# A change to a kernel

A Trainium2 kernel in Tile. Each change is traced through the code before it is run; then its result is given, and at the end why.

## The inputs

From the reference program:

~~~python
kernel_name = 'mk_decoder_preln_d1_seqx_r4_9ad3fe'
~~~

The reference program's inputs, by name, type and shape:

~~~text
x: float32 [16, 128, 256]
ctx_1024: float32 [16, 128, 256]
L0_attn_latent_w: float32 [256, 72]
L0_attn_latent_b: float32 [72]
L0_attn_Wd_w: float32 [16, 256, 72]
L0_attn_Wd_b: float32 [16, 72]
L0_attn_out_w: float32 [1152, 256]
L0_attn_out_b: float32 [256]
L0_xattn_w: float32 [1, 1, 256]
L0_xattn_u: float32 [1, 1, 256]
L0_ffn_router_w: float32 [8, 256]
L0_ffn_w_gate: float32 [8, 512, 256]
L0_ffn_w_up: float32 [8, 512, 256]
L0_ffn_w_down: float32 [8, 256, 512]
~~~

## The kernel

This version passes the check below.

~~~python
from contextlib import ExitStack
import concourse.bass as bass
import concourse.tile as tile
from concourse import mybir
from concourse.bass import ts
from concourse.masks import make_identity
from concourse._compat import with_exitstack
F32 = mybir.dt.float32
BF16 = mybir.dt.bfloat16
I32 = mybir.dt.int32
AF = mybir.ActivationFunctionType
ALU = mybir.AluOpType
AX = mybir.AxisListType
PSUM = bass.MemoryType.PSUM
DRAM = bass.MemoryType.DRAM
P = 128
B = 16
T = 128
N = B * T
C = 256
NC = C // P
H = 16
L = 72
E = 8
F = 512
NF = F // P
GB = 2
NG = B // GB
GT = GB * T
HG = 4
NHG = H // HG
NU = B * NHG
UG = GB * NHG
NP = H // 2
LB = P - L
LR = L - LB
RB = 4
EPS = 1e-5
JITTER2 = 0.02
NEG = -3.0e38
WU0 = NC * F
WD0 = 2 * NC * F
WE = 2 * NC * F + NF * C
AHEAD = 3
LW = 4
FIRST_B = 12
S1 = (2 * FIRST_B * T - E * (P - 1) + P - 1) // P
S3 = 8
assert S1 + S3 <= (2 * N - E * (P - 1) + P - 1) // P
S2 = (2 * N + E * (P - 1)) // P - S1 - S3
NS = S1 + S2 + S3
SLOT0 = NU + 2
TILES = [[0], [1], [2], [3], [NP], [4], [5, 6], [7]]
TILES_1 = [[], [], [0], [1], [2, 3], [NP, 4], [5, 6], [7]]
@with_exitstack
def decoder_kernel(
    ctx: ExitStack,
    tc: tile.TileContext,
    x: bass.AP,
    cx: bass.AP,
    latw: bass.AP,
    latb: bass.AP,
    latb_c: bass.AP,
    wq: bass.AP,
    bq: bass.AP,
    outw: bass.AP,
    outb: bass.AP,
    dec: bass.AP,
    bonus: bass.AP,
    rw: bass.AP,
    wg: bass.AP,
    wu: bass.AP,
    wd: bass.AP,
    out: bass.AP,
):
    nc = tc.nc
    const = ctx.enter_context(tc.tile_pool(name="const", bufs=1))
    xpool = ctx.enter_context(tc.tile_pool(name="xpool", bufs=7))
    small = ctx.enter_context(tc.tile_pool(name="small", bufs=4))
    rows_p = ctx.enter_context(tc.tile_pool(name="rows", bufs=2))
    xr_p = ctx.enter_context(tc.tile_pool(name="xr", bufs=AHEAD + 1))
    rp = ctx.enter_context(tc.tile_pool(name="rp", bufs=1))
    late = ctx.enter_context(tc.tile_pool(name="late", bufs=2))
    psum = ctx.enter_context(tc.tile_pool(name="psum", bufs=2, space=PSUM))
    dram = ctx.enter_context(tc.tile_pool(name="dram", bufs=1, space=DRAM))
    st = ctx.enter_context(ExitStack())
    wpool = st.enter_context(tc.tile_pool(name="wpool", bufs=1))
    qpool = st.enter_context(tc.tile_pool(name="qpool", bufs=5))
    gpool = st.enter_context(tc.tile_pool(name="gpool", bufs=2))
    wk = st.enter_context(tc.tile_pool(name="wk", bufs=2))
    xn2 = dram.tile([N, C], F32, tag="xn2", name="xn2")
    lists = dram.tile([E * N + P, LW], I32, tag="lists", name="lists")
    acc = dram.tile([N + P, C], F32, tag="acc", name="acc")
    out2 = out.rearrange("b t c -> (b t) c")
    ctx.enter_context(tc.manual_schedule())
    def bank(tag, name, bufs=2):
        return psum.tile([P, 512], F32, tag=tag, name=name, bufs=bufs)
    xs, cxs = {}, {}
    def load_x(b):
        xt = xpool.tile([P, C], F32, tag="x", name=f"x_{b}")
        nc.sync.dma_start(xt, x[b])
        xs[b] = xt
    def load_ctx(b):
        t = late.tile([P, NC, T], F32, tag="cx", name=f"cx_{b}", bufs=2)
        nc.sync.dma_start(t, cx[b])
        cxs[b] = t
    load_x(0)
    xs[1] = xpool.tile([P, C], F32, tag="x", name="x_1")
    nc.scalar.dma_start(xs[1], x[1])
    latw_sb = const.tile([P, NC, L], F32, tag="latw", name="latw_sb")
    nc.scalar.dma_start(latw_sb, latw)
    bq_sb = const.tile([P, NP + 1], F32, tag="bq", name="bq_sb")
    bq2 = bq.rearrange("l (i o) -> l i o", o=2)
    nc.scalar.dma_start(bq_sb[0:L, 0:NP], bq2[:, :, 0])
    nc.scalar.dma_start(bq_sb[L:P, 0:NP], bq2[0:LB, :, 1])
    latb_c_sb = const.tile([L, 1], F32, tag="latbc", name="latb_c_sb")
    nc.scalar.dma_start(latb_c_sb, latb_c)
    nc.scalar.dma_start(
        bq_sb[:, NP : NP + 1], bq[LB:L].rearrange("r (i o) -> (r i) o", o=2)[:, 1:2]
    )
    wq_sb = wpool.tile([P, NC, NP, 2 * L], F32, tag="wq", name="wq_sb")
    for u in range(2):
        for c in range(NC):
            nc.sync.dma_start(
                wq_sb[:, c, ts(u, HG)],
                wq[:, c, ts(u, 2 * HG)].rearrange("p (i o) l -> p i (o l)", o=2),
            )
    for b in range(GB, 2 * GB):
        load_x(b)
    dec_sb = const.tile([P, NC], F32, tag="dec", name="dec_sb")
    nc.sync.dma_start(dec_sb, dec)
    u_sb = const.tile([P, NC], F32, tag="u", name="u_sb")
    nc.sync.dma_start(u_sb, bonus)
    load_ctx(0)
    outb_sb = const.tile([P, C], F32, tag="outb", name="outb_sb")
    nc.sync.dma_start(outb_sb, outb.to_broadcast([P, C]))
    rw_sb = const.tile([P, NC, E], F32, tag="rw", name="rw_sb")
    nc.sync.dma_start(rw_sb, rw)
    outw_sb = const.tile([P, NP + 1, C], F32, tag="outw", name="outw_sb")
    def load_outw():
        outw2 = outw.rearrange("l (i o) c -> l i o c", o=2)
        nc.sync.dma_start(outw_sb[0:L, 0:NP, :], outw2[:, :, 0, :])
        nc.sync.dma_start(outw_sb[L:P, 0:NP, :], outw2[0:LB, :, 1, :])
        nc.sync.dma_start(
            outw_sb[:, NP, :], outw[LB:L].rearrange("r (i o) c -> (r i) o c", o=2)[:, 1, :]
        )
    ident = const.tile([P, P], F32, tag="ident", name="ident")
    make_identity(nc, ident)
    mhalf = const.tile([P, GB], F32, tag="mhalf", name="mhalf")
    nc.gpsimd.memset(mhalf, -0.5)
    rev = const.tile([P, E], F32, tag="rev", name="rev")
    eid = const.tile([P, E], F32, tag="eid", name="eid")
    ebase = const.tile([P, E], F32, tag="ebase", name="ebase")
    before = const.tile([P, P], F32, tag="before", name="before")
    ones = const.tile([P, P], F32, tag="ones", name="ones")
    iotas = const.tile([P, max(S1, S2)], F32, tag="iotas", name="iotas")
    seg = const.tile([P, E], F32, tag="seg", name="seg")
    taken = const.tile([P, E], F32, tag="taken", name="taken")
    ewt = const.tile([P, NC, 2, T], F32, tag="ewt", name="ewt")
    ew = const.tile([P, NC], F32, tag="ew", name="ew")
    identb = wpool.tile([P, P], BF16, tag="identb", name="identb")
    maskb = wpool.tile([P, HG, T], BF16, tag="maskb", name="maskb")
    QL = N // P
    blank = const.tile([P, QL, LW], I32, tag="blank", name="blank")
    def masks():
        nc.gpsimd.tensor_copy(identb, ident)
        nc.gpsimd.memset(maskb, 0.0)
        nc.gpsimd.affine_select(
            out=maskb,
            in_=maskb,
            compare_op=ALU.is_ge,
            fill=NEG,
            base=0,
            pattern=[[0, HG], [-1, T]],
            channel_multiplier=1,
        )
    def decays():
        nc.scalar.activation(ew, dec_sb, AF.Exp)
        nc.gpsimd.memset(ewt, 1.0)
        nc.gpsimd.memset(ewt[:, :, :, 0:1], 0.0)
        nc.gpsimd.memset(ewt[:, :, :, T - 1 : T], 0.0)
        for c in range(NC):
            nc.gpsimd.tensor_scalar_mul(ewt[:, c], ewt[:, c], ew[:, c : c + 1])
    def constants():
        for t, step, base in ((rev, -1, E), (eid, 1, 0), (ebase, N, 0)):
            nc.gpsimd.iota(
                t,
                pattern=[[step, E]],
                base=base,
                channel_multiplier=0,
                allow_small_or_imprecise_dtypes=True,
            )
        nc.gpsimd.memset(before, 1.0)
        nc.gpsimd.affine_select(
            out=before,
            in_=before,
            compare_op=ALU.is_gt,
            fill=0.0,
            base=0,
            pattern=[[1, P]],
            channel_multiplier=-1,
        )
        nc.gpsimd.memset(ones, 1.0)
        nc.gpsimd.iota(
            iotas,
            pattern=[[1, max(S1, S2)]],
            base=0,
            channel_multiplier=0,
            allow_small_or_imprecise_dtypes=True,
        )
        nc.gpsimd.memset(seg, 1.0)
        nc.gpsimd.memset(taken, 0.0)
        nc.gpsimd.memset(blank, 0)
        place = blank[:, :, 1]
        nc.gpsimd.iota(place, pattern=[[1, QL]], base=0, channel_multiplier=QL)
        nc.vector.tensor_single_scalar(place, place, P - 1, ALU.bitwise_and)
        nc.vector.tensor_single_scalar(place, place, N, ALU.bitwise_or)
    def blanks():
        for e in range(E):
            nc.sync.dma_start(lists[ts(e, N), :].rearrange("(p q) w -> p q w", p=P), blank)
        nc.sync.dma_start(
            lists[E * N : E * N + P, :].rearrange("(p q) w -> p q w", q=QL), blank[0 : P // QL]
        )
    wall = const.tile([P, E, WE], F32, tag="wall", name="wall")
    def load_expert(e, k):
        if k == 0:
            nc.sync.dma_start(wall[:, e, 0:WU0], wg[e].rearrange("p c f -> p (c f)"))
        if k == 1:
            nc.sync.dma_start(wall[:, e, WU0:WD0], wu[e].rearrange("p c f -> p (c f)"))
        if k == 2:
            nc.sync.dma_start(wall[:, e, WD0:WE], wd[e].rearrange("p f c -> p (f c)"))
    def rstd_of(var, n, name):
        nc.vector.tensor_scalar_add(var, var, EPS)
        rs = small.tile([P, GB], F32, tag="rs", name=f"rs_{name}")
        nc.gpsimd.tensor_tensor(rs[:, :n], var, mhalf[:, :n], ALU.pow)
        return rs
    def stats(mv, src, name):
        bn = small.tile([P, 6], F32, tag="bn", name=f"bn_{name}")
        nc.vector.bn_stats(bn, src)
        nc.vector.bn_aggr(mv, bn)
    mva, rsa, xns, pxns, xnT, kvT, kvN, q, qrest = {}, {}, {}, {}, {}, {}, {}, {}, {}
    def group_stats(g):
        mva[g] = small.tile([P, GB, 2], F32, tag="mv4", name=f"mv4_{g}", bufs=2)
        for i in range(GB):
            stats(mva[g][:, i, :], xs[g * GB + i], f"a{g}_{i}")
        rsa[g] = rstd_of(mva[g][:, :, 1], GB, f"a{g}")
    def less_mean(mean, rs, n, name):
        nb = small.tile([P, GB], F32, tag="nb", name=f"nb_{name}")
        nc.vector.scalar_tensor_tensor(nb[:, :n], mean, -1.0, rs[:, :n], ALU.mult, ALU.mult)
        return nb
    def group_norm(g):
        mv, rs = mva.pop(g), rsa.pop(g)
        xns[g] = []
        nb = less_mean(mv[:, :, 0], rs, GB, f"a{g}") if g else None
        for i in range(GB):
            xt = xs[g * GB + i]
            xn = wk.tile([P, C], F32, tag="xn", name=f"xn_{g}_{i}")
            if g:
                nc.scalar.activation(
                    xn, xt, AF.Identity, bias=nb[:, i : i + 1], scale=rs[:, i : i + 1]
                )
            else:
                nc.vector.tensor_scalar(
                    xn, xt, mv[:, i, 0:1], rs[:, i : i + 1], ALU.subtract, ALU.mult
                )
            xns[g].append(xn)
    def group_bias(g):
        for i in range(GB):
            xt = xs[g * GB + i]
            nc.gpsimd.tensor_add(xt, xt, outb_sb)
    def group_turn(g):
        pxns[g] = bank("t", f"pxn_{g}").rearrange("p (i c t) -> p i c t", i=GB, c=NC)
        for i, xn in enumerate(xns.pop(g)):
            for c in range(NC):
                nc.tensor.transpose(pxns[g][:, i, c, :], xn[:, ts(c, P)], ident)
    def group_turned(g):
        nT = gpool.tile([P, NC, GT], F32, tag="xnT", name=f"xnT_{g}")
        nc.vector.tensor_copy(
            nT.rearrange("p c (i t) -> p i c t", i=GB), pxns.pop(g)
        )
        xnT[g] = nT
    pks = {}
    def group_latents(g):
        pk = bank("mm", f"pk_{g}")
        for c in range(NC):
            nc.tensor.matmul(
                pk[:L, :GT],
                latw_sb[:, c, :],
                xnT[g][:, c, :],
                start=(c == 0),
                stop=(c == NC - 1),
            )
        pks[g] = pk
    def group_latents_out(g):
        kT = gpool.tile([L, GT], F32, tag="kvT", name=f"kvT_{g}")
        nc.vector.tensor_scalar_add(kT, pks.pop(g)[:L, :GT], latb_c_sb)
        kvT[g] = kT
    def group_values(g):
        pn = bank("t", f"pn_{g}")
        for i in range(GB):
            nc.tensor.transpose(pn[:, ts(i, L)], kvT[g][:, ts(i, T)], ident[:L, :L])
        pks[g] = pn
    def group_values_out(g):
        kN = gpool.tile([P, GB * L], F32, tag="kvN", name=f"kvN_{g}")
        nc.vector.tensor_copy(kN, pks.pop(g)[:, : GB * L])
        kvN[g] = kN
    wqr_sb = wpool.tile([P, NC, LR, NP], F32, tag="wqr", name="wqr_sb")
    def query_tile(g, i):
        u, j = divmod(i, HG)
        if i == NP:
            qrest[g] = qpool.tile([P, GT], F32, tag="qr", name=f"qr_{g}", bufs=1)
            to = qrest[g]
            w = wqr_sb.rearrange("p c r i -> p c (r i)")
        else:
            if j == 0:
                q[g, 2 * u] = qpool.tile([P, HG, GT], F32, tag="q", name=f"q_{g}_{2 * u}")
            to = q[g, 2 * u][:, j, :]
            w = wq_sb[:, :, i, 0:P]
        pq = bank("mm", f"pq_{g}_{i}")
        for c in range(NC):
            nc.tensor.matmul(
                pq[:, :GT], w[:, c, :], xnT[g][:, c, :], start=(c == 0), stop=(c == NC - 1)
            )
        return pq, to
    def query_tile_out(g, i, pq, to):
        nc.scalar.activation(to, pq[:, :GT], AF.Identity, bias=bq_sb[:, i : i + 1], scale=0.25)
    qds = {}
    def rest_queries(g):
        qds[g] = dram.tile([P, GT], F32, tag="qd", name=f"qd_{g}", bufs=2)
        nc.sync.dma_start(qds[g], qrest[g])
    def odd_queries(g, u):
        qb = qpool.tile([L, HG, GT], F32, tag="q", name=f"q_{g}_{2 * u + 1}")
        nc.sync.dma_start(qb[0:LB], q[g, 2 * u][L:P])
        if g == 0:
            for j in range(HG):
                nc.sync.dma_start(qb[LB:L, j, :], qrest[g][u * HG + j : P : NP, :])
        else:
            qd = qds[g].rearrange("(r i) t -> r i t", i=NP)
            nc.sync.dma_start(qb[LB:L], qd[:, ts(u, HG), :])
        q[g, 2 * u + 1] = qb
    pss, probs, sums_of, pts, aTs, pys, yP, yds, pos = {}, {}, {}, {}, {}, {}, {}, {}, {}
    def scores(b, hg):
        g, i = divmod(b, GB)
        ps = bank("s", f"ps_{b}_{hg}").rearrange("p (j t) -> p j t", j=HG)
        nc.tensor.matmul(ps, identb, maskb, start=True, stop=False)
        for j in range(HG):
            nc.tensor.matmul(
                ps[:, j, :],
                q[g, hg][0:L, j, ts(i, T)],
                kvT[g][:, ts(i, T)],
                start=False,
                stop=(j == HG - 1),
            )
        pss[b, hg] = ps
    def maxima(b, hg):
        ps = pss[b, hg]
        nm = small.tile([P, HG], F32, tag="nm", name=f"nm_{b}_{hg}")
        nc.vector.tensor_reduce(nm, ps, AX.X, ALU.max, negate=True)
        sums_of[b, hg] = nm
    def exps(b, hg):
        ps, nm = pss.pop((b, hg)), sums_of[b, hg]
        pr = wk.tile([P, HG, T], F32, tag="pr", name=f"pr_{b}_{hg}", bufs=3)
        sums = small.tile([P, HG], F32, tag="sums", name=f"sums_{b}_{hg}")
        for j in range(HG):
            nc.scalar.activation(
                pr[:, j, :],
                ps[:, j, :],
                AF.Exp,
                bias=nm[:, j : j + 1],
                accum_out=sums[:, j : j + 1],
            )
        probs[b, hg], sums_of[b, hg] = pr, sums
    def normalize(b, hg):
        pr, sums = probs[b, hg], sums_of.pop((b, hg))
        rsum = small.tile([P, HG], F32, tag="rsum", name=f"rsum_{b}_{hg}")
        nc.vector.reciprocal(rsum, sums)
        nc.gpsimd.tensor_mul(pr, pr, rsum.unsqueeze(2).to_broadcast([P, HG, T]))
    def turn_probs(b, hg):
        pt = bank("t", f"pt_{b}_{hg}").rearrange("p (j t) -> p j t", j=HG)
        pr = probs.pop((b, hg))
        for j in range(HG):
            nc.tensor.transpose(pt[:, j, :], pr[:, j, :], ident)
        aT = wk.tile([P, HG, T], F32, tag="aT", name=f"aT_{b}_{hg}")
        nc.scalar.copy(aT, pt)
        aTs[b, hg] = aT
    def values(b, hg):
        g, i = divmod(b, GB)
        py = bank("y", f"py_{b}_{hg}", bufs=1).rearrange("p (j t) -> p j t", j=HG)
        nc.tensor.matmul(
            py[:L], kvN[g][:, ts(i, L)], aTs.pop((b, hg)), start=True, stop=True
        )
        pys[b, hg] = py
    def values_out(b, hg):
        py = pys.pop((b, hg))
        if hg == 0:
            yP[b] = late.tile([P, NP + 1, T], F32, tag="yP", name=f"yP_{b}")
            yds[b] = dram.tile([LR, NP, T], F32, tag="yd", name=f"yd_{b}", bufs=2)
        yp, u = yP[b], hg // 2
        if hg % 2 == 0:
            nc.scalar.copy(yp[0:L, ts(u, HG), :], py[:L])
        else:
            yb = late.tile([L, HG, T], F32, tag="yB", name=f"yB_{b}_{hg}", bufs=2)
            nc.scalar.copy(yb, py[:L])
            nc.sync.dma_start(yp[L:P, ts(u, HG), :], yb[0:LB])
            nc.sync.dma_start(yds[b][:, ts(u, HG), :], yb[LB:L])
    def rest_values(b):
        nc.sync.dma_start(yP[b][:, NP, :], yds.pop(b).rearrange("r i t -> (r i) t"))
    def project(b, tiles):
        if 0 in tiles:
            pos[b] = bank("o", f"po_{b}", bufs=1)
        for i in tiles:
            nc.tensor.matmul(
                pos[b][:, :C], yP[b][:, i, :], outw_sb[:, i, :], start=(i == 0), stop=(i == NP)
            )
    kvs, ss, bws, mvb, rsb, en, pws, mvc, rsc, rows = {}, {}, {}, {}, {}, {}, {}, {}, {}, {}
    def wkv_exps(b):
        v = cxs.pop(b)
        kv = late.tile([P, NC, 2, T], F32, tag="kv", name=f"kv_{b}", bufs=1)
        s = late.tile([P, NC, 2, T], F32, tag="S", name=f"S_{b}", bufs=2)
        nc.scalar.activation(kv[:, :, 1, :], v, AF.Exp)
        for c in range(NC):
            nc.scalar.activation(s[:, c, 1, :], v[:, c, :], AF.Exp, bias=u_sb[:, c : c + 1])
        nc.gpsimd.tensor_mul(kv[:, :, 0, :], kv[:, :, 1, :], v)
        nc.gpsimd.tensor_mul(s[:, :, 0, :], s[:, :, 1, :], v)
        kvs[b], ss[b] = kv, s
    decay = ewt.rearrange("p c a t -> p (c a t)")
    def wkv_back(b):
        bw = late.tile([P, NC * 2, T], F32, tag="bw", name=f"bw_{b}", bufs=1)
        nc.vector.tensor_tensor_scan(
            bw.rearrange("p r t -> p (r t)")[:, ::-1],
            decay[:, ::-1],
            kvs[b].rearrange("p c a t -> p (c a t)")[:, ::-1],
            0.0,
            ALU.mult,
            ALU.add,
        )
        bws[b] = bw
    def wkv_back_add(b):
        s, bw = ss[b].rearrange("p c a t -> p (c a) t"), bws.pop(b)
        nc.gpsimd.tensor_add(s[:, :, 0 : T - 1], s[:, :, 0 : T - 1], bw[:, :, 1:T])
    def wkv_forth(b):
        kv = kvs[b].rearrange("p c a t -> p (c a t)")
        nc.vector.tensor_tensor_scan(kv, decay, kv, 0.0, ALU.mult, ALU.add)
    def wkv_forth_add(b):
        s, kv = ss[b].rearrange("p c a t -> p (c a) t"), kvs.pop(b)
        fw = kv.rearrange("p c a t -> p (c a) t")
        nc.gpsimd.tensor_add(s[:, :, 1:T], s[:, :, 1:T], fw[:, :, 0 : T - 1])
    def residual(b):
        xt = xs[b]
        yP.pop(b)
        nc.vector.tensor_add(xt, pos.pop(b)[:, :C], xt)
        mvb[b] = small.tile([P, 2], F32, tag="mvb", name=f"mvb_{b}")
        stats(mvb[b], xt, f"b{b}")
        rsb[b] = rstd_of(mvb[b][:, 1:2], 1, f"b{b}")
    def receptance(b):
        t = small.tile([P, 2], F32, tag="nr", name=f"nr_{b}")
        nc.vector.tensor_scalar_mul(t[:, 0:1], rsb.pop(b)[:, 0:1], -1.0)
        nc.vector.scalar_tensor_tensor(
            t[:, 1:2], mvb.pop(b)[:, 0:1], -1.0, t[:, 0:1], ALU.mult, ALU.mult
        )
        rsb[b] = t
    def receptance_exp(b):
        t = rsb.pop(b)
        en[b] = late.tile([P, C], F32, tag="r", name=f"r_{b}", bufs=2)
        nc.scalar.activation(en[b], xs[b], AF.Exp, bias=t[:, 1:2], scale=t[:, 0:1])
    def wkv_turn(b):
        s = ss.pop(b)
        pw = bank("t", f"pw_{b}").rearrange("p (a c t) -> p a c t", a=2, c=NC)
        for a in (1, 0):
            for c in range(NC):
                nc.tensor.transpose(pw[:, a, c, :], s[:, c, a, :], ident)
        pws[b] = pw.rearrange("p a c t -> p a (c t)")
    def mix_1(b):
        nc.vector.scalar_tensor_tensor(en[b], en[b], 1.0, pws[b][:, 1, :], ALU.add, ALU.mult)
    def mix_2(b):
        r = en.pop(b)
        nc.vector.reciprocal(r, r)
        nc.vector.tensor_mul(r, pws.pop(b)[:, 0, :], r)
        nc.gpsimd.tensor_add(xs[b], xs[b], r)
    def store_sum(b):
        nc.sync.dma_start(acc[ts(b, T), :], xs[b])
    def mix_stats(b):
        mvc[b] = small.tile([P, 2], F32, tag="mvc", name=f"mvc_{b}")
        stats(mvc[b], xs[b], f"c{b}")
        rsc[b] = rstd_of(mvc[b][:, 1:2], 1, f"c{b}")
    def mix_shift(b):
        mvc[b] = less_mean(mvc[b][:, 0:1], rsc[b], 1, f"c{b}")
    def mix_row(b):
        n2 = rows_p.tile([P, C], F32, tag="row", name=f"row_{b}")
        nc.scalar.activation(
            n2, xs.pop(b), AF.Identity, bias=mvc.pop(b)[:, 0:1], scale=rsc.pop(b)[:, 0:1]
        )
        rows[b] = n2
    def store_row(b):
        nc.sync.dma_start(xn2[ts(b, T), :], rows.pop(b))
    lg, x2Ts, routes = {}, {}, {}
    def logits_turn(b):
        n2 = rows[b]
        pt = bank("t", f"px2_{b}")
        for c in range(NC):
            nc.tensor.transpose(pt[:, ts(c, T)], n2[:, ts(c, P)], ident)
        x2Ts[b] = pt
    def logits_turned(b):
        x2T = late.tile([P, NC, T], F32, tag="x2T", name=f"x2T_{b}", bufs=1)
        nc.vector.tensor_copy(x2T, x2Ts.pop(b)[:, : NC * T].rearrange("p (c t) -> p c t", c=NC))
        x2Ts[b] = x2T
    def logits(b):
        x2T = x2Ts.pop(b)
        pl = bank("mm", f"pl_{b}")
        for c in range(NC):
            nc.tensor.matmul(
                pl[:, :E], x2T[:, c, :], rw_sb[:, c, :], start=(c == 0), stop=(c == NC - 1)
            )
        x2Ts[b] = pl
    def pair(name, r):
        return small.tile([P, RB, 2, E], F32, tag=name, name=f"{name}_{r}", bufs=1)
    def logits_out(b):
        r, k = divmod(b, RB)
        if k == 0:
            lg[r] = pair("src", r)
        nc.vector.tensor_copy(lg[r][:, k, 0, :], x2Ts.pop(b)[:, :E])
    def route(r):
        src = lg.pop(r)
        logits = src[:, :, 0, :]
        def tok(name):
            return small.tile([P, RB, 2], F32, tag=name, name=f"{name}_{r}", bufs=1)
        def over(t):
            return t.unsqueeze(2).to_broadcast([P, RB, E])
        revb = rev.unsqueeze(1).to_broadcast([P, RB, E])
        oh, d, kp = pair("oh", r), pair("d", r), pair("kp", r)
        m, first, g = tok("m"), tok("first"), tok("g")
        ab = small.tile([P, RB, E], F32, tag="ab", name=f"ab_{r}", bufs=1)
        nc.vector.scalar_tensor_tensor(ab, logits, -1.0, logits, ALU.mult, ALU.max)
        for n in range(2):
            s, o = src[:, :, n, :], oh[:, :, n, :]
            nc.vector.tensor_reduce(m[:, :, n], s, AX.X, ALU.max)
            nc.vector.tensor_tensor(o, s, over(m[:, :, n]), ALU.is_equal)
            nc.vector.tensor_mul(o, o, revb)
            nc.vector.tensor_reduce(first[:, :, n], o, AX.X, ALU.max)
            nc.vector.tensor_tensor(o, o, over(first[:, :, n]), ALU.is_equal)
            if n == 0:
                nc.vector.scalar_tensor_tensor(src[:, :, 1, :], o, NEG, s, ALU.mult, ALU.add)
            yield
        sel = small.tile([P, RB, E], F32, tag="sel", name=f"sel_{r}", bufs=1)
        nc.vector.tensor_add(sel, oh[:, :, 0, :], oh[:, :, 1, :])
        for n in range(2):
            nc.vector.tensor_sub(d[:, :, n, :], over(m[:, :, n]), src[:, :, n, :])
            nc.vector.tensor_tensor(kp[:, :, n, :], ab, over(m[:, :, n]), ALU.max)
        nc.vector.scalar_tensor_tensor(kp, kp, JITTER2, d, ALU.mult, ALU.is_ge)
        nc.scalar.activation(d, d, AF.Exp, scale=-1.0)
        yield
        pf = bank("mm", f"pf_{r}")[:, 0 : RB * E].rearrange("p (r e) -> p r e", e=E)
        nc.tensor.matmul(pf, before, sel, start=True, stop=False)
        for k in range(1, RB):
            nc.tensor.matmul(pf[:, k:RB, :], ones, sel[:, 0 : RB - k, :], start=False, stop=False)
        nc.tensor.matmul(
            pf, ones, taken.unsqueeze(1).to_broadcast([P, RB, E]), start=False, stop=True
        )
        nc.vector.tensor_mul(d, d, kp)
        nc.vector.tensor_reduce(g, d, AX.X, ALU.add)
        nc.vector.reciprocal(g, g)
        entry = small.tile([P, RB, 2, LW], I32, tag="entry", name=f"entry_{r}", bufs=1)
        nc.gpsimd.memset(entry[:, :, :, 3], 0)
        for w in range(2):
            nc.gpsimd.iota(
                entry[:, :, :, w],
                pattern=[[T, RB], [0, 2]],
                base=r * RB * T,
                channel_multiplier=1,
            )
        nc.gpsimd.tensor_copy(entry[:, :, :, 2].bitcast(F32), g)
        yield
        pos = small.tile([P, RB, E], F32, tag="pos", name=f"pos_{r}", bufs=1)
        nc.vector.tensor_tensor(
            pos, pf, ebase.unsqueeze(1).to_broadcast([P, RB, E]), ALU.add
        )
        for n in range(2):
            nc.vector.tensor_mul(d[:, :, n, :], oh[:, :, n, :], pos)
        placef = tok("placef")
        nc.vector.tensor_reduce(placef, d, AX.X, ALU.add)
        place = small.tile([P, RB, 2], I32, tag="place", name=f"place_{r}", bufs=1)
        nc.vector.tensor_copy(place, placef)
        new = small.tile([P, E], F32, tag="new", name=f"new_{r}", bufs=1)
        nc.vector.tensor_reduce(new, sel.rearrange("p r e -> p e r"), AX.X, ALU.add)
        nc.vector.tensor_add(taken, taken, new)
        yield
        for k in range(RB):
            for n in range(2):
                i = nc.gpsimd.indirect_dma_start(
                    out=lists,
                    out_offset=bass.IndirectOffsetOnAxis(ap=place[:, k, n : n + 1], axis=0),
                    in_=entry[:, k, n, :],
                    in_offset=None,
                )
                tc.declare_no_dep(i.ins, group="places", reason="entries of their own")
                tc.add_to_no_dep_group("places", i.ins)
                nc.gpsimd.memset(pad, 0.0)
                yield
    pad = const.tile([P, 1], F32, tag="pad", name="pad")
    def counts(name):
        pc = bank("mm", f"pc{name}")
        nc.tensor.matmul(pc[:, 0:E], ones, taken, start=True, stop=True)
        c = rp.tile([P, E], F32, tag=f"cnt{name}", name=f"cnt{name}")
        nc.vector.tensor_copy(c, pc[:, 0:E])
        return c
    def whole(c, add, name):
        f = rp.tile([P, E], F32, tag=f"wf{name}", name=f"wf{name}")
        nc.vector.tensor_scalar_add(f, c, float(add))
        i = rp.tile([P, E], I32, tag=f"wi{name}", name=f"wi{name}")
        nc.vector.tensor_copy(i, f)
        nc.vector.tensor_single_scalar(i, i, 7, ALU.logical_shift_right)
        nc.vector.tensor_copy(f, i)
        return f
    def table(slots, sizes, skip, name):
        cum = rp.tile([P, E], F32, tag=f"cum{name}", name=f"cum{name}")
        nc.vector.tensor_tensor_scan(cum, seg, sizes, 0.0, ALU.mult, ALU.add)
        lead = rp.tile([P, E], F32, tag=f"lead{name}", name=f"lead{name}")
        nc.vector.tensor_sub(lead, cum, sizes)
        if skip is not None:
            nc.vector.tensor_sub(lead, lead, skip)
        io = iotas[:, 0:slots]
        past = rp.tile([P, slots, E], F32, tag="past", name=f"past{name}")
        nc.vector.tensor_tensor(
            past,
            io.unsqueeze(2).to_broadcast([P, slots, E]),
            cum.unsqueeze(1).to_broadcast([P, slots, E]),
            ALU.is_ge,
        )
        ex = rp.tile([P, slots], F32, tag=f"ex{name}", name=f"ex{name}")
        nc.vector.tensor_reduce(ex, past, AX.X, ALU.add)
        nc.vector.tensor_tensor(
            past,
            ex.unsqueeze(2).to_broadcast([P, slots, E]),
            eid.unsqueeze(1).to_broadcast([P, slots, E]),
            ALU.is_equal,
        )
        nc.vector.tensor_mul(past, past, lead.unsqueeze(1).to_broadcast([P, slots, E]))
        at = rp.tile([P, slots], F32, tag=f"at{name}", name=f"at{name}")
        nc.vector.tensor_reduce(at, past, AX.X, ALU.add)
        nc.vector.tensor_sub(at, io, at)
        nc.vector.tensor_scalar_mul(at, at, float(P))
        nc.vector.scalar_tensor_tensor(at, ex, float(N), at, ALU.mult, ALU.add)
        nc.vector.tensor_scalar_min(at, at, float(E * N))
        nc.vector.tensor_scalar_min(ex, ex, float(E - 1))
        ints = rp.tile([P, 2, slots], I32, tag=f"ints{name}", name=f"ints{name}")
        nc.vector.tensor_copy(ints[:, 0, :], ex)
        nc.vector.tensor_copy(ints[:, 1, :], at)
        return {"ex": ints[0:1, 0, :], "at": ints[0:1, 1, :], "n": slots, "first": skip is None}
    def share(sizes, most, name):
        cum = rp.tile([P, E], F32, tag=f"sc{name}", name=f"sc{name}")
        nc.vector.tensor_tensor_scan(cum, seg, sizes, 0.0, ALU.mult, ALU.add)
        nc.vector.tensor_scalar_min(cum, cum, float(most))
        took = rp.tile([P, E], F32, tag=f"took{name}", name=f"took{name}")
        nc.vector.tensor_copy(took[:, 0:1], cum[:, 0:1])
        nc.vector.tensor_sub(took[:, 1:E], cum[:, 1:E], cum[:, 0 : E - 1])
        return took
    slots, xrs, entries, took, tables = [], {}, {}, [], []
    def load_values(t, what, j, k, engine, high, into):
        m = min(4, t["n"] - k)
        _, vals = nc.values_load_multi_w_load_instructions(
            t[what][:, k : k + m],
            engines=[engine],
            min_val=0,
            max_val=high,
            skip_runtime_bounds_check_because="the table is clipped",
        )
        for n in range(m):
            into[j + n] = vals[n]
    def list_slots(t):
        starts = {}
        for k in range(t["n"]):
            j = len(slots)
            slots.append((t, k))
            if k % 4 == 0:
                load_values(t, "at", j, k, mybir.EngineType.SP, E * N, starts)
            e = small.tile([P, LW], I32, tag="en", name=f"en_{j}", bufs=NS)
            nc.sync.dma_start(e, lists[bass.ds(starts.pop(j), P), :])
            entries[j] = e
    def first_table():
        whole1 = whole(counts("1"), 0, "1")
        took.append(share(whole1, S1, "1"))
        tables.append(table(S1, whole1, None, "1"))
    def last_tables_1():
        cnt = counts("2")
        full = whole(cnt, 0, "3")
        nc.vector.tensor_sub(full, full, took[0])
        last = share(full, S3, "3")
        both = rp.tile([P, E], F32, tag="both", name="both")
        nc.vector.tensor_add(both, took[0], last)
        left = whole(cnt, P - 1, "2")
        nc.vector.tensor_sub(left, left, both)
        tables.append(table(S2, left, both, "2"))
        took.append(last)
    def last_tables_2():
        tables.append(table(S3, took[1], took[0], "3"))
    def list_tables():
        while tables:
            list_slots(tables.pop(0))
    def fetch(j):
        t, k = slots[j]
        xr = xr_p.tile([P, C], F32, tag="xr", name=f"xr_{j}")
        nc.gpsimd.indirect_dma_start(
            out=xr,
            out_offset=None,
            in_=xn2[0 : FIRST_B * T, :] if t["first"] else xn2,
            in_offset=bass.IndirectOffsetOnAxis(ap=entries[j][:, 0:1], axis=0),
        )
        xrs[j] = xr
    hpools, xTs, hs, hTs, regs = [], {}, {}, {}, {}
    def turn(j):
        xr = xrs.pop(j)
        pt = bank("t", f"pxr_{j}")
        for c in range(NC):
            nc.tensor.transpose(pt[:, ts(c, P)], xr[:, ts(c, P)], ident)
        xT = hpools[0].tile([P, NC, P], F32, tag="xT", name=f"xT_{j}")
        nc.vector.tensor_copy(xT, pt[:, : NC * P].rearrange("p (c t) -> p c t", c=NC))
        xTs[j] = xT
    def up(j):
        t, k = slots[j]
        if k % 4 == 0:
            load_values(t, "ex", j, k, mybir.EngineType.PE, E - 1, regs)
        e = regs[j]
        xT = xTs.pop(j)
        pg = bank("s", f"pg_{j}")
        pu = bank("yo"[j % 2], f"pu_{j}", bufs=1)
        for o, base in ((pg, 0), (pu, WU0)):
            for c in range(NC):
                nc.tensor.matmul(
                    o,
                    xT[:, c, :],
                    wall[:, bass.ds(e, 1), base + c * F : base + (c + 1) * F],
                    start=(c == 0),
                    stop=(c == NC - 1),
                )
        sl = hpools[0].tile([P, F], F32, tag="sl", name=f"sl_{j}")
        nc.scalar.activation(sl, pg, AF.Silu)
        h = hpools[0].tile([P, F], F32, tag="h", name=f"h_{j}")
        nc.vector.tensor_mul(h, sl, pu)
        hs[j] = h
    def flip(j):
        h = hs.pop(j)
        ph = bank("t", f"ph_{j}").rearrange("p (f t) -> p f t", f=NF)
        for f in range(NF):
            nc.tensor.transpose(ph[:, f, :], h[:, ts(f, P)], ident)
        hT = hpools[0].tile([P, NF, P], F32, tag="hT", name=f"hT_{j}")
        nc.scalar.copy(hT, ph)
        hTs[j] = hT
    def down(j):
        e = regs.pop(j)
        hT = hTs.pop(j)
        pd = bank("mm", f"pd_{j}")
        for f in range(NF):
            nc.tensor.matmul(
                pd[:, :C],
                hT[:, f, :],
                wall[:, bass.ds(e, 1), WD0 + f * C : WD0 + (f + 1) * C],
                start=(f == 0),
                stop=(f == NF - 1),
            )
        en = entries.pop(j)
        y = hpools[0].tile([P, C], F32, tag="y", name=f"y_{j}", bufs=3)
        nc.vector.tensor_scalar_mul(y, pd[:, :C], en[:, 2:3].bitcast(F32))
        if j == S1 + S2:
            nc.sync.dma_start(out2, acc[0:N, :])
        nc.gpsimd.indirect_dma_start(
            out=acc if j < S1 + S2 else out2,
            out_offset=bass.IndirectOffsetOnAxis(ap=en[:, 1:2], axis=0),
            in_=y,
            in_offset=None,
            compute_op=ALU.add,
        )
    plan = {}
    def at(step, place, fn, *args):
        plan.setdefault((step, place), []).append((fn, args))
    def run(step, place):
        for fn, args in plan.pop((step, place), []):
            fn(*args)
    def route_part(r):
        if r not in routes:
            routes[r] = route(r)
        next(routes[r], None)
    for g in range(1, NG):
        z = UG * (g - 1)
        if g == 1:
            at(0, "B", group_stats, g)
            at(0, "C", group_norm, g)
            at(1, "B", group_turn, g)
            at(1, "C", group_turned, g)
            at(2, "A", group_latents, g)
            at(2, "B", group_latents_out, g)
            at(3, "C", group_values, g)
            at(4, "A", group_values_out, g)
            at(3, "A", group_bias, g)
        else:
            for i in range(GB):
                at(z - UG + 2 + i, "pre", load_x, g * GB + i)
            at(z - 3, "C", group_stats, g)
            at(z - 2, "C", group_norm, g)
            at(z - 1, "A", group_bias, g)
            at(z - 1, "C", group_turn, g)
            at(z, "pre", group_turned, g)
            at(z, "B", group_latents, g)
            at(z, "C", group_latents_out, g)
            at(z + 1, "C", group_values, g)
            at(z + 2, "A", group_values_out, g)
    at(1, "A", group_bias, 0)
    at(5, "A", blanks)
    for b in range(B):
        s = NHG * b
        if b + 1 < B:
            at(s + 2, "pre", load_ctx, b + 1)
        at(s + 1, "C", wkv_exps, b)
        at(s + 2, "B", wkv_back, b)
        at(s + 3, "A", wkv_back_add, b)
        at(s + 4, "B", wkv_forth, b)
        at(s + 5, "A", wkv_forth_add, b)
        at(s + 5, "B", project, b, (0, 1))
        at(s + 6, "B", project, b, (2, 3))
        at(s + 6, "C", rest_values, b)
        at(s + 7, "B", project, b, (4, 5))
        if b < B - 1:
            at(s + 7, "C", project, b, (6, 7, NP))
            at(s + 8, "pre", residual, b)
        else:
            at(s + 7, "B", project, b, (6, 7, NP))
            at(s + 7, "B", residual, b)
        at(s + 8, "B", receptance, b)
        at(s + 8, "B", wkv_turn, b)
        at(s + 8, "C", receptance_exp, b)
        at(s + 9, "A", mix_1, b)
        at(s + 9, "B", mix_2, b)
        at(s + 10, "B", mix_stats, b)
        at(s + 10, "C", store_sum, b)
        at(s + 11, "pre", mix_shift, b)
        at(s + 11, "A", mix_row, b)
        at(s + 11, "B", logits_turn, b)
        at(s + 11, "C", logits_turned, b)
        at(s + 12, "A", store_row, b)
        at(s + 12, "B", logits, b)
        at(s + 12, "C", logits_out, b)
        if b < E:
            for k in range(3):
                at(s + 11 + k, "C", load_expert, b, k)
        if b % RB == RB - 1:
            r = b // RB
            for step, place in ((13, "B"), (13, "C"), (14, "B"), (15, "B"), (15, "C")):
                at(s + step, place, route_part, r)
            for k in range(2 * RB):
                if b < FIRST_B - 1:
                    at(s + 16 + k, "A", route_part, r)
                else:
                    at(s + 16 + k // 4, "AC"[k // 2 % 2], route_part, r)
        if b == FIRST_B - 1:
            at(s + 16, "B", first_table)
            at(s + 18, "C", list_tables)
            for j in range(AHEAD):
                at(s + 20 + (j + 1) // 2, "A", fetch, j)
        if b == B - 1:
            at(s + 16, "B", last_tables_1)
            at(s + 17, "B", last_tables_2)
            at(s + 18, "C", list_tables)
    masks()
    group_stats(0)
    group_norm(0)
    group_turn(0)
    group_turned(0)
    decays()
    constants()
    group_latents(0)
    nc.vector.tensor_scalar_mul(bq_sb, bq_sb, 0.25)
    group_latents_out(0)
    for i in range(HG):
        query_tile_out(0, i, *query_tile(0, i))
    nc.gpsimd.tensor_copy(wqr_sb, wq_sb[:, :, :, P : 2 * L].rearrange("p c i r -> p c r i"))
    group_values(0)
    group_values_out(0)
    def first_rest():
        query_tile_out(0, NP, *query_tile(0, NP))
        odd_queries(0, 0)
        load_outw()
    at(0, "pre", first_rest)
    late_tiles = {0: [4, 5], 1: [6, 7]}
    for s in range(SLOT0 + NS + 1):
        j = s - SLOT0
        unit = divmod(s, NHG)
        past = divmod(s - 2, NHG)
        if s < NU:
            scores(*unit)
        if 1 <= s < NU + 1:
            normalize(*divmod(s - 1, NHG))
        run(s, "pre")
        if 2 <= s < NU + 2:
            turn_probs(*past)
        run(s, "A")
        if s < NU:
            maxima(*unit)
            exps(*unit)
        g, i = divmod(s, UG)
        tiles = [(0, t) for t in late_tiles.get(s, [])]
        if g + 1 < NG:
            tiles += [(g + 1, t) for t in (TILES_1 if g == 0 else TILES)[i]]
        made = [(n, t, *query_tile(n, t)) for n, t in tiles[:2]]
        run(s, "B")
        if 2 <= s < NU + 2:
            values(*past)
            values_out(*past)
        for n, t, pq, to in made:
            query_tile_out(n, t, pq, to)
        for n, t in tiles[2:]:
            query_tile_out(n, t, *query_tile(n, t))
        for n, t in tiles:
            if t == NP:
                rest_queries(n)
            if t == 5 and n:
                odd_queries(n, 0)
            if t == 7:
                odd_queries(n, 1)
        if j == 0:
            st.close()
            hpools.append(ctx.enter_context(tc.tile_pool(name="hp", bufs=2)))
            turn(0)
        if j >= 0:
            if j + AHEAD < NS:
                fetch(j + AHEAD)
            if j < NS:
                up(j)
        run(s, "C")
        if j >= 0:
            if j + 1 < NS:
                turn(j + 1)
            if j >= 1:
                down(j - 1)
            if j < NS:
                flip(j)
    assert not plan and len(slots) == NS
def _laid_out(a):
    n = "L0_attn_"
    def rows(w, k):
        return w.reshape(k, P, -1).transpose(1, 0, 2)
    wq = a[n + "Wd_w"].transpose(1, 0, 2)
    f = "L0_ffn_"
    return {
        "x": a["x"],
        "cx": a["ctx_1024"].reshape(B, T, NC, P).transpose(0, 3, 2, 1),
        "latw": rows(a[n + "latent_w"], NC),
        "latb": a[n + "latent_b"].reshape(1, L),
        "latb_c": a[n + "latent_b"].reshape(L, 1),
        "wq": wq.reshape(NC, P, H, L).transpose(1, 0, 2, 3),
        "bq": a[n + "Wd_b"].transpose(1, 0),
        "outw": a[n + "out_w"].reshape(H, L, C).transpose(1, 0, 2),
        "outb": a[n + "out_b"].reshape(1, C),
        "dec": a["L0_xattn_w"].reshape(NC, P).transpose(1, 0),
        "bonus": a["L0_xattn_u"].reshape(NC, P).transpose(1, 0),
        "rw": rows(a[f + "router_w"].transpose(1, 0), NC),
        "wg": a[f + "w_gate"].reshape(E, F, NC, P).transpose(0, 3, 2, 1),
        "wu": a[f + "w_up"].reshape(E, F, NC, P).transpose(0, 3, 2, 1),
        "wd": a[f + "w_down"].reshape(E, C, NF, P).transpose(0, 3, 2, 1),
    }
def kernel(**inputs):
    import numpy as _np
    import concourse.bacc as _bacc
    import concourse.tile as _tile
    from concourse import mybir as _mybir
    from concourse.bass_utils import run_bass_kernel_spmd as _run
    nc = _bacc.Bacc("TRN2", target_bir_lowering=False, num_devices=1)
    arrays, args = {}, []
    for name, a in _laid_out({k: _np.asarray(v) for k, v in inputs.items()}).items():
        a = _np.ascontiguousarray(a)
        arrays[f"in_{name}_dram"] = a
        args.append(
            nc.dram_tensor(
                f"in_{name}_dram", a.shape, _mybir.dt.from_np(a.dtype), kind="ExternalInput"
            ).ap()
        )
    args.append(nc.dram_tensor("out_0_dram", (B, T, C), F32, kind="ExternalOutput").ap())
    with _tile.TileContext(nc) as tc:
        decoder_kernel(tc, *args)
    r = _run(nc, [arrays], core_ids=[0])
    return r.results[0]["out_0_dram"]
~~~

## The check

Each version is built for the chip and then run in the instruction-level simulator with its race detector on. The run must end, and the outputs must be finite and agree with the reference within bounds. A version can fail by a data race, a semaphore race, a deadlock, NaN or inf, wrong values, a read of memory that it has not written, or a refusal by the build. The simulator fills memory that was never written with NaN and refuses most reads of bytes that still belong to an earlier tile. Tile gives a tile its slot at its first write; tiles of one tag take their slots in the order in which the code first writes them, while other ready work may be reordered; a deadlock over slots is found when the kernel is built.

## Change 1, to the kernel above

~~~diff
--- before.py
+++ after.py
@@ -43,13 +43,16 @@
 WE = 2 * NC * F + NF * C
 AHEAD = 3
 LW = 4
-FIRST_B = 12
-S1 = (2 * FIRST_B * T - E * (P - 1) + P - 1) // P
+def sure(b):
+    return (2 * b * T - E * (P - 1) + P - 1) // P
+FIRST_B = (8, 12)
+S1 = [sure(FIRST_B[0]), sure(FIRST_B[1]) - sure(FIRST_B[0])]
+SF = sum(S1)
 S3 = 8
-assert S1 + S3 <= (2 * N - E * (P - 1) + P - 1) // P
-S2 = (2 * N + E * (P - 1)) // P - S1 - S3
-NS = S1 + S2 + S3
-SLOT0 = NU + 2
+assert SF + S3 <= sure(B)
+S2 = (2 * N + E * (P - 1)) // P - SF - S3
+NS = SF + S2 + S3
+SLOT0 = NU
 TILES = [[0], [1], [2], [3], [NP], [4], [5, 6], [7]]
 TILES_1 = [[], [], [0], [1], [2, 3], [NP, 4], [5, 6], [7]]
 @with_exitstack
@@ -84,10 +87,10 @@
     psum = ctx.enter_context(tc.tile_pool(name="psum", bufs=2, space=PSUM))
     dram = ctx.enter_context(tc.tile_pool(name="dram", bufs=1, space=DRAM))
     st = ctx.enter_context(ExitStack())
+    gpool = ctx.enter_context(tc.tile_pool(name="gpool", bufs=2))
+    wk = ctx.enter_context(tc.tile_pool(name="wk", bufs=2))
     wpool = st.enter_context(tc.tile_pool(name="wpool", bufs=1))
     qpool = st.enter_context(tc.tile_pool(name="qpool", bufs=5))
-    gpool = st.enter_context(tc.tile_pool(name="gpool", bufs=2))
-    wk = st.enter_context(tc.tile_pool(name="wk", bufs=2))
     xn2 = dram.tile([N, C], F32, tag="xn2", name="xn2")
     lists = dram.tile([E * N + P, LW], I32, tag="lists", name="lists")
     acc = dram.tile([N + P, C], F32, tag="acc", name="acc")
@@ -153,7 +156,7 @@
     ebase = const.tile([P, E], F32, tag="ebase", name="ebase")
     before = const.tile([P, P], F32, tag="before", name="before")
     ones = const.tile([P, P], F32, tag="ones", name="ones")
-    iotas = const.tile([P, max(S1, S2)], F32, tag="iotas", name="iotas")
+    iotas = const.tile([P, max(*S1, S2, S3)], F32, tag="iotas", name="iotas")
     seg = const.tile([P, E], F32, tag="seg", name="seg")
     taken = const.tile([P, E], F32, tag="taken", name="taken")
     ewt = const.tile([P, NC, 2, T], F32, tag="ewt", name="ewt")
@@ -203,7 +206,7 @@
         nc.gpsimd.memset(ones, 1.0)
         nc.gpsimd.iota(
             iotas,
-            pattern=[[1, max(S1, S2)]],
+            pattern=[[1, max(*S1, S2, S3)]],
             base=0,
             channel_multiplier=0,
             allow_small_or_imprecise_dtypes=True,
@@ -611,7 +614,7 @@
         nc.vector.tensor_single_scalar(i, i, 7, ALU.logical_shift_right)
         nc.vector.tensor_copy(f, i)
         return f
-    def table(slots, sizes, skip, name):
+    def table(slots, sizes, skip, name, rows=N):
         cum = rp.tile([P, E], F32, tag=f"cum{name}", name=f"cum{name}")
         nc.vector.tensor_tensor_scan(cum, seg, sizes, 0.0, ALU.mult, ALU.add)
         lead = rp.tile([P, E], F32, tag=f"lead{name}", name=f"lead{name}")
@@ -645,7 +648,7 @@
         ints = rp.tile([P, 2, slots], I32, tag=f"ints{name}", name=f"ints{name}")
         nc.vector.tensor_copy(ints[:, 0, :], ex)
         nc.vector.tensor_copy(ints[:, 1, :], at)
-        return {"ex": ints[0:1, 0, :], "at": ints[0:1, 1, :], "n": slots, "first": skip is None}
+        return {"ex": ints[0:1, 0, :], "at": ints[0:1, 1, :], "n": slots, "rows": rows, "listed": 0}
     def share(sizes, most, name):
         cum = rp.tile([P, E], F32, tag=f"sc{name}", name=f"sc{name}")
         nc.vector.tensor_tensor_scan(cum, seg, sizes, 0.0, ALU.mult, ALU.add)
@@ -666,20 +669,30 @@
         )
         for n in range(m):
             into[j + n] = vals[n]
-    def list_slots(t):
-        starts = {}
-        for k in range(t["n"]):
-            j = len(slots)
-            slots.append((t, k))
+    starts = {}
+    def list_slots(n):
+        for _ in range(n):
+            t = tables[0]
+            k, j = t["listed"], len(slots)
             if k % 4 == 0:
                 load_values(t, "at", j, k, mybir.EngineType.SP, E * N, starts)
+            slots.append((t, k))
             e = small.tile([P, LW], I32, tag="en", name=f"en_{j}", bufs=NS)
             nc.sync.dma_start(e, lists[bass.ds(starts.pop(j), P), :])
             entries[j] = e
-    def first_table():
-        whole1 = whole(counts("1"), 0, "1")
-        took.append(share(whole1, S1, "1"))
-        tables.append(table(S1, whole1, None, "1"))
+            t["listed"] += 1
+            if t["listed"] == t["n"]:
+                tables.pop(0)
+    def first_table(i):
+        name = str(i)
+        sizes = whole(counts(name), 0, name)
+        skip = took[0] if i else None
+        if i:
+            nc.vector.tensor_sub(sizes, sizes, skip)
+        took.append(share(sizes, S1[i], name))
+        tables.append(table(S1[i], sizes, skip, name, FIRST_B[i] * T))
+        if i:
+            nc.vector.tensor_add(took[0], took[0], took.pop())
     def last_tables_1():
         cnt = counts("2")
         full = whole(cnt, 0, "3")
@@ -693,16 +706,13 @@
         took.append(last)
     def last_tables_2():
         tables.append(table(S3, took[1], took[0], "3"))
-    def list_tables():
-        while tables:
-            list_slots(tables.pop(0))
     def fetch(j):
         t, k = slots[j]
         xr = xr_p.tile([P, C], F32, tag="xr", name=f"xr_{j}")
         nc.gpsimd.indirect_dma_start(
             out=xr,
             out_offset=None,
-            in_=xn2[0 : FIRST_B * T, :] if t["first"] else xn2,
+            in_=xn2[0 : t["rows"], :],
             in_offset=bass.IndirectOffsetOnAxis(ap=entries[j][:, 0:1], axis=0),
         )
         xrs[j] = xr
@@ -722,7 +732,7 @@
         e = regs[j]
         xT = xTs.pop(j)
         pg = bank("s", f"pg_{j}")
-        pu = bank("yo"[j % 2], f"pu_{j}", bufs=1)
+        pu = bank("y" if j < 4 else "yo"[j % 2], f"pu_{j}", bufs=1)
         for o, base in ((pg, 0), (pu, WU0)):
             for c in range(NC):
                 nc.tensor.matmul(
@@ -760,10 +770,10 @@
         en = entries.pop(j)
         y = hpools[0].tile([P, C], F32, tag="y", name=f"y_{j}", bufs=3)
         nc.vector.tensor_scalar_mul(y, pd[:, :C], en[:, 2:3].bitcast(F32))
-        if j == S1 + S2:
+        if j == SF + S2:
             nc.sync.dma_start(out2, acc[0:N, :])
         nc.gpsimd.indirect_dma_start(
-            out=acc if j < S1 + S2 else out2,
+            out=acc if j < SF + S2 else out2,
             out_offset=bass.IndirectOffsetOnAxis(ap=en[:, 1:2], axis=0),
             in_=y,
             in_offset=None,
@@ -805,6 +815,62 @@
             at(z + 2, "A", group_values_out, g)
     at(1, "A", group_bias, 0)
     at(5, "A", blanks)
+    usual = {
+        "residual": (8, "pre"),
+        "receptance": (8, "B"),
+        "wkv_turn": (8, "B"),
+        "receptance_exp": (8, "C"),
+        "mix_1": (9, "A"),
+        "mix_2": (9, "B"),
+        "mix_stats": (10, "B"),
+        "store_sum": (10, "C"),
+        "mix_shift": (11, "pre"),
+        "mix_row": (11, "A"),
+        "logits_turn": (11, "C"),
+        "logits_turned": (12, "A"),
+        "store_row": (12, "A"),
+        "logits": (12, "B"),
+        "logits_out": (12, "C"),
+    }
+    last = {
+        "residual": (7, "B"),
+        "receptance": (7, "C"),
+        "receptance_exp": (8, "A"),
+        "wkv_turn": (8, "B"),
+        "mix_1": (8, "C"),
+        "mix_2": (8, "C"),
+        "mix_stats": (9, "B"),
+        "store_sum": (9, "C"),
+        "mix_shift": (9, "C"),
+        "mix_row": (10, "A"),
+        "logits_turn": (10, "B"),
+        "logits_turned": (10, "C"),
+        "store_row": (10, "C"),
+        "logits": (11, "B"),
+        "logits_out": (11, "C"),
+    }
+    last_but_one = dict(usual)
+    for name in ("wkv_turn", "mix_1", "mix_2"):
+        last_but_one[name] = (9, "B")
+    for name in ("logits_turn", "logits_turned"):
+        last_but_one[name] = (11, "B")
+    stages = {
+        "residual": residual,
+        "receptance": receptance,
+        "receptance_exp": receptance_exp,
+        "wkv_turn": wkv_turn,
+        "mix_1": mix_1,
+        "mix_2": mix_2,
+        "mix_stats": mix_stats,
+        "store_sum": store_sum,
+        "mix_shift": mix_shift,
+        "mix_row": mix_row,
+        "logits_turn": logits_turn,
+        "logits_turned": logits_turned,
+        "store_row": store_row,
+        "logits": logits,
+        "logits_out": logits_out,
+    }
     for b in range(B):
         s = NHG * b
         if b + 1 < B:
@@ -818,47 +884,36 @@
         at(s + 6, "B", project, b, (2, 3))
         at(s + 6, "C", rest_values, b)
         at(s + 7, "B", project, b, (4, 5))
-        if b < B - 1:
-            at(s + 7, "C", project, b, (6, 7, NP))
-            at(s + 8, "pre", residual, b)
-        else:
-            at(s + 7, "B", project, b, (6, 7, NP))
-            at(s + 7, "B", residual, b)
-        at(s + 8, "B", receptance, b)
-        at(s + 8, "B", wkv_turn, b)
-        at(s + 8, "C", receptance_exp, b)
-        at(s + 9, "A", mix_1, b)
-        at(s + 9, "B", mix_2, b)
-        at(s + 10, "B", mix_stats, b)
-        at(s + 10, "C", store_sum, b)
-        at(s + 11, "pre", mix_shift, b)
-        at(s + 11, "A", mix_row, b)
-        at(s + 11, "B", logits_turn, b)
-        at(s + 11, "C", logits_turned, b)
-        at(s + 12, "A", store_row, b)
-        at(s + 12, "B", logits, b)
-        at(s + 12, "C", logits_out, b)
+        at(s + 7, "C" if b < B - 1 else "B", project, b, (6, 7, NP))
+        for name, (step, place) in {B - 2: last_but_one, B - 1: last}.get(b, usual).items():
+            at(s + step, place, stages[name], b)
         if b < E:
             for k in range(3):
                 at(s + 11 + k, "C", load_expert, b, k)
         if b % RB == RB - 1:
             r = b // RB
-            for step, place in ((13, "B"), (13, "C"), (14, "B"), (15, "B"), (15, "C")):
+            parts = ((13, "B"), (13, "C"), (14, "B"), (15, "B"), (15, "C"))
+            if b == B - 1:
+                parts = ((12, "B"), (12, "C"), (13, "B"), (14, "B"), (14, "C"))
+            for step, place in parts:
                 at(s + step, place, route_part, r)
             for k in range(2 * RB):
-                if b < FIRST_B - 1:
+                if b < B - 1:
                     at(s + 16 + k, "A", route_part, r)
                 else:
-                    at(s + 16 + k // 4, "AC"[k // 2 % 2], route_part, r)
-        if b == FIRST_B - 1:
-            at(s + 16, "B", first_table)
-            at(s + 18, "C", list_tables)
-            for j in range(AHEAD):
-                at(s + 20 + (j + 1) // 2, "A", fetch, j)
+                    at(s + 15 + k // 4, "AC"[k // 2 % 2], route_part, r)
+        if b + 1 in FIRST_B:
+            i = FIRST_B.index(b + 1)
+            at(s + 18, "C", first_table, i)
+            for k in range(0, S1[i], 2 if i else 1):
+                at(s + 24 + (k // 2 if i else k), "C", list_slots, min(2 if i else 1, S1[i] - k))
         if b == B - 1:
-            at(s + 16, "B", last_tables_1)
-            at(s + 17, "B", last_tables_2)
-            at(s + 18, "C", list_tables)
+            at(s + 15, "B", last_tables_1)
+            at(s + 16, "B", last_tables_2)
+            for k in range(0, S2 + S3, 4):
+                at(s + 17 + k // 4, "C", list_slots, min(4, S2 + S3 - k))
+    for j in range(AHEAD):
+        at(SLOT0 - 2 + (j + 1) // 2, "A", fetch, j)
     masks()
     group_stats(0)
     group_norm(0)
~~~

### Trace

1. The diff in order.
 - Constants: `sure(b)`, `FIRST_B = (8, 12)`, list `S1`, `SF`, `S2`, `NS`, `SLOT0 = NU`.
 - Pools: `gpool` and `wk` move from `st` to `ctx`, ahead of `wpool` and `qpool`.
 - `iotas`: width and its iota pattern.
 - `table`: new `rows`, `listed` fields. `list_slots(n)` is incremental, with an outer `starts`.
 - `first_table(i)`: two first tables, new `rp` tags with suffix "0".
 - `fetch`: gathers from `xn2[0:t["rows"]]`.
 - `up`: `pu` uses bank "y" for j < 4. `down`: `SF + S2`.
 - Plan: stage dictionaries for the usual, last-but-one and last batch; new steps for route parts, tables, listing and prefetch.

2. Constants. `sure(b)` is (256b − 889)//128, giving 9, 17, 25 for 8, 12, 16. So `S1 = [9, 8]`, `SF = 17`, and the assert is 25 <= 25. `S2` = 39 − 17 − 8 = 14, `NS` = 39, `SLOT0` = 64. The widest slice of `iotas` is 14 = `max(9, 8, 14, 8)`. The loop ends at step 103, so every planned step is reached.

3. Space, in bytes per partition, rounding to 32.
 - Fixed pools: `const` 113536 before (`wall` 98304), now 113504 as `iotas` goes 96 to 64; `xpool` 7168; `small` 4192; `rows` 2048; `xr` 4096; `late` 26624.
 - `rp`: before 1888; now counts 96, whole 256, tables 288 + 192 + 320 + 192, `past` 448, shares 192, `both` 32, total 2016.
 - `gpool` 7296, `wk` 12288, `wpool` 11520, `qpool` 21504.
 - New total 212256, against about 212992 (208 KiB, which the Trainium skill's SBUF page gives as usable). It fits, 96 above the old total.
 - `hp` needs 2048 + 3·4096 + 3072 = 17408, inside the 33024 freed by `st.close()`.

4. Does anything closed at step 64 still get used? `wpool` holds `identb`, `maskb`, `wq_sb`, `wqr_sb`; `qpool` holds the queries. The last `scores` is s = 63 and no query tile is made at g = 8. At 64 and 65 `turn_probs` and `values` read `pr`, `aT`, `kvN`, in the moved pools. `wpool` and `qpool` are the last opened of the pools, so they close from the top. Closed.

5. Bank "y"/"o", one slot each. Step 64: `values` writes py_62 and `values_out` copies it, then `up(0)` writes pu_0 and `tensor_mul(h, sl, pu)` reads it. Step 65 repeats with py_63 and pu_1. po_15 lives from `project` at 65 B to `residual` at 67 B. The first pu in "o" is j = 5 at step 69. po_14 is read at 64 pre. No crossing hold.

6. Tag "t", two slots.
 - Usual: `logits_turn` now holds from s+11 C to s+12 A, which is residue 3 C to 0 A mod 4; `wkv_turn` holds residue 0 B to 1 B. `group_turn` holds 7 C to 8 pre. At 7 C both pxn and px2 are held, with pxn first, since the group loop plans before the batch loop. At 8, `run(s, "pre")` frees pxn before `turn_probs` needs a slot. `group_values` holds 1 C to 2 A, beside one pt.
 - Step 64: px2_13 and pt are held, then px2_13 is copied in A, then `turn(0)`, `turn(1)`, `flip(0)`, each copied at once.
 - b = 14: `wkv_turn`, `mix_1`, `mix_2` all at 65 B in dictionary order; `logits_turn`, `logits_turned` at 67 B.
 - b = 15: pw from 68 B to 68 C, px2 from 70 B to 70 C, both before the C-place `turn`. No cycle.

7. Tag "mm". At 16 B, pq, pk and pl can be three at once; pl waits for pq, whose reader `query_tile_out` is on ACT and depends only on earlier PE work, so no cycle. `counts` at 46 C, 62 C, 75 B are read at once. r = 3's pf is written at 74 B (the fourth `next`) and read at 74 C, ahead of `down`. pl_15: 71 B to 71 C.

8. Stage order for b = 15 (s = 60): `residual` 67 B is planned after both `project` calls; `receptance` 67 C; `receptance_exp` 68 A; `mix_1`, `mix_2` 68 C; `mix_stats` 69 B; `store_sum`, `mix_shift` 69 C; `mix_row` 70 A pops `xs`; `logits_turn` 70 B; `store_row` 70 C after `logits_turned`; `logits` 71 B; `logits_out` 71 C. Route parts start at 72 B. x2T's single buffer: b = 14 is read at 68 B, b = 15 written at 70 C. Each producer precedes its reader.

9. Are the counts taken at the right time? `taken` is updated by the fifth route part: r = 1 at 43 C, r = 2 at 59 C, r = 3 at 74 C. `first_table(0)` at 46 sees 8 batches, `first_table(1)` at 62 sees 12, `last_tables_1` at 75 B sees 16. Sums of whole blocks are at least 9, then 17 − 9 = 8, then 25 − 17 = 8.

10. Table arithmetic. For i = 1, `sizes` becomes whole minus `took[0]`, nonnegative since counts grow. `lead` = cum − sizes − skip, so a block number is slot − (cum − sizes) + skip: the blocks after those taken. `tensor_add(took[0], took[0], took.pop())` evaluates `took[0]` before popping the second share, leaving one entry with 17 blocks. `last_tables_1` then appends `last` as `took[1]`. `left` sums to at most 39 − 17 − 8 = 14. The "0" and "1" tags are separate, and `past` is consumed within each table.

11. Listing. r = 1 scatters run at 44..51 A; slots 0..8 are listed at 52..60 C. r = 2 scatters at 60..67 A; slots 9..16 at 68..71 C. r = 3 scatters at 75 A to 76 C; slots 17..38 at 77..82 C. So every listed full block is filled first.
 Could a scatter at 61 A race with the read of `lists` at 60 C? The no-dependency group covers only the scatters; the read is outside it, so Tile orders it against both sides. The rows differ as well: listed blocks are full and later entries go behind them.
 `entry` and `place` have one buffer: r = 2's last use is 67 A, r = 3 writes at 74. `k % 4` uses `t["listed"]`, so loads come at k = 0, 4, 8; table 0's last loads m = 1. `starts` keeps the loaded values between calls, at most four. In the last group of calls `t = tables[0]` is re-read each trip, so crossing from 14 to 8 slots works.

12. Fetch timing. j = 0 at 62 A, j = 1, 2 at 63 A; afterwards j + 3 at step 64 + j. Slot 9 is fetched at 70 (listed 68 C), 16 at 77 (listed 71 C), 17 at 78 (listed 77 C), 38 at 99. Every one is listed earlier. Rows: table 0's tokens are below 1024, table 1's below 1536; `store_row(11)` is at 56 and `store_row(15)` at 70 C. `xr` has four buffers; `turn(0)` precedes `fetch(3)`.

13. `acc`. `down(0)` at 65 adds into `acc` before `store_sum(14)` at 66 C and `store_sum(15)` at 69 C. Does a store wipe out an addition? Tables 0 and 1 name rows below 1536, stored by 54 C (b = 11); the later stores touch rows 1792 and up. `out=acc` covers the whole tensor, so Tile serialises store and scatter. `down(17)` comes at 82, after all stores. `down(31)` copies `acc` to `out2` first. Blank entries occur only in the 14 slots of table "2", with rows from N on, inside `acc`.

14. Weights. `load_expert(7, 2)` is at 28 + 13 = 41, before `up(0)` at 64. `load_values` for "ex" has k = 0 at j = 0, 9, 17, 31, so every `regs[j]` exists; `down` pops it one step later.

15. Weighing. No fault found. The riskiest new access is the `lists` read for slot 8 between r = 2's scatters, closed by the read lying outside the "places" group and by the filled blocks of step 11. The remaining doubts are the tight SBUF total and register life on SP. The forecast is a pass.

Verdict before the run: it passes the check (chance of passing: 84 in 100).

### Result

The version passed the check.

## Why change 1 passed

A near version deadlocked:

~~~text
DeadlockException: Deadlock detected!
Tile pc0_2989 (needed by I-2990, InstMatmult from kernel.py::605) is waiting for a slot of tag 'mm' of pool 'psum' (bufs=2); all of that tag's slots are held by pq_6_5_2983, pq_6_6_2986.
If the tiles on a line above must be live at the same time, raise bufs= for their tag or give some of them another tag.
  line 1031, in kernel: with _tile.TileContext(nc) as tc:
~~~

From that version to this one:

~~~diff
--- before.py
+++ after.py
@@ -905,5 +905,5 @@
         if b + 1 in FIRST_B:
             i = FIRST_B.index(b + 1)
-            at(s + 18, "B", first_table, i)
+            at(s + 18, "C", first_table, i)
             for k in range(0, S1[i], 2 if i else 1):
                 at(s + 24 + (k // 2 if i else k), "C", list_slots, min(2 if i else 1, S1[i] - k))
~~~

The place where it could most easily have broken is the slot of `pc0` in the two-slot tag 'mm'. `first_table(0)` falls at step 28 + 18 = 46. There g = 5 and i = 6, so `TILES[6]` is `[5, 6]`, and `made` issues the matmuls of pq_6_5 and pq_6_6 before `run(s, "B")`. Both slots are then held, and their only readers, the `query_tile_out` calls, stand after `run(s, "B")`.

The near version called `counts` inside that run. The message names the result: pc0 waits, with both slots held by pq_6_5 and pq_6_6. The cycle is likely this one: on PE, `values(*past)` stands behind the pc0 matmul; on ACT, `values_out` must read what `values` writes and stands before the two `query_tile_out` activations that would free the slots. The message names the holders, not this route through ACT.

`at(s + 18, "C", first_table, i)` places the count after both readers, so a slot comes free without any PE work behind pc0. The second table, at step 62, meets no query tile, since g + 1 = 8 is not below `NG`.

The rule, from code and message: where `tc.manual_schedule()` fixes an engine's order, as here, and all slots of a tag are held, a new tile's first write must not precede, on its engine, work that the release of every one of those slots depends on.

On a chip. No chip run of this version is shown, and a pass in the simulator leaves that open.

The trace in hindsight. The forecast was right. Step 7 is the step that decided it: it placed `counts` at "46 C", but closed it with "read at once", which tells of pc0's own release and not of who holds both slots when it asks.

Step 7 is also false in "pl waits for pq, whose reader query_tile_out is on ACT and depends only on earlier PE work". In ACT's code order that reader follows `values_out`, which needs `values`, PE work behind pl. At step 16 pl_1 can take the slot of pk_3, freed by `group_latents_out` on DVE, which needs no later PE work.

Step 15 named "the `lists` read for slot 8" as the riskiest access and did not weigh pc0's slot, where the near version broke. The pass settles the open doubts about SBUF space and SP registers for the build and the simulator.

To carry over. When a new PSUM tile of a shared tag is placed into a software-pipelined step, list which tiles hold that tag's slots at that exact place, and check that the instruction releasing at least one of them does not depend on work queued behind the new tile's first write on its own engine.
